# A change to a kernel

A Trainium2 kernel in raw Bass. Each change is traced through the code before it is run; then its result is given, and at the end why.

## The inputs

From the reference program:

~~~python
kernel_name = 'mk_flamingo_gated_d4_seqx_r8_5ed4c8'
~~~

The reference program's inputs, by name, type and shape:

~~~text
x: float32 [16, 128, 256]
ctx_2048: float32 [16, 128, 256]
g_xattn: float32 [4]
g_ffn: float32 [4]
L0_xattn_time_decay: float32 [256]
L0_xattn_time_first: float32 [256]
L0_ffn_input2: float32 [256, 256]
L0_ffn_scale: float32 []
L0_ffn_scale1: float32 []
L1_xattn_Wh: float32 [2, 128, 128]
L1_xattn_wg_w: float32 [256, 256]
L1_xattn_wo_w: float32 [256, 256]
L1_xattn_gn_gamma: float32 [256]
L1_xattn_gn_beta: float32 [256]
L1_ffn_gate_w: float32 [256, 32]
L1_ffn_wg: float32 [32, 256, 96]
L1_ffn_wu: float32 [32, 256, 96]
L1_ffn_wd: float32 [32, 96, 256]
L1_ffn_sg: float32 [256, 192]
L1_ffn_su: float32 [256, 192]
L1_ffn_sd: float32 [192, 256]
L2_ffn_gate_w: float32 [704, 256]
L2_ffn_up_w: float32 [704, 256]
L2_ffn_down_w: float32 [256, 704]
L2_ffn_gate_s: float32 [704]
L2_ffn_up_s: float32 [704]
L2_ffn_down_s: float32 [256]
L3_ffn_gate_w: float32 [1024, 256]
L3_ffn_gate_b: float32 [1024]
L3_ffn_val_w: float32 [1024, 256]
L3_ffn_val_b: float32 [1024]
L3_ffn_out_w: float32 [256, 1024]
L3_ffn_out_b: float32 [256]
~~~

## The kernel

This version passes the check below. Parts that the changes do not touch are left out, as marked.

~~~python
from contextlib import ExitStack
import concourse.bass as bass
from concourse import mybir
B, T, C = 16, 128, 256
P = 128
CH = C // P
GB = 4
NG = B // GB
W = GB * T
EPS = 1e-5
GN_EPS = 1e-3
F32 = mybir.dt.float32
# ... lines 13 to 17 left out
AX = mybir.AxisListType
class Steps:
    def __init__(self, eng, sem, base=0, guard=None):
        self.eng, self.sem, self.base, self.guard, self.n = eng, sem, base, guard, 0
    def on(self, ins):
        self.n += 1
        ins.then_inc(self.sem, 1)
    def __call__(self, ins):
        self.on(ins)
        self.eng.wait_ge(self.sem, self.base + self.n)
        if self.guard:
            self.eng.sem_inc(self.guard, 1)
class Phase:
    def __init__(self, nc, ctx, name):
        self.nc, self.ctx, self.name = nc, ctx, name
# ... lines 33 to 42 left out
    def sem(self, name):
        s = self.ctx.enter_context(self.nc.semaphore(f"{self.name}_{name}"))
        self.sems.append(s.num)
        return s
    def sb(self, name, shape, dt=F32):
        return self.ctx.enter_context(self.nc.sbuf_tensor(f"{self.name}_{name}", shape, dt))
# ... lines 49 to 52 left out
    def __init__(self, ph, stats, eps, scale=1.0):
# ... lines 54 to 59 left out
        step = Steps(dve, self.chain)
# ... lines 61 to 81 left out
def load_phase(nc, ctx, a, g):
    ph = Phase(nc, ctx, "load")
    loaded = ph.sem("loaded")
# ... lines 85 to 88 left out
    with nc.Block() as block:
        @block.sync
        def _(sp):
            sp.dma_start(g.x[:], a["x"].rearrange("b t c -> t b c")).then_inc(loaded, 16)
            sp.dma_start(gates_in[:], a["gates"]).then_inc(loaded, 16)
            sp.dma_start(g.ident[:], a["ident"]).then_inc(loaded, 16)
            sp.wait_ge(loaded, 48)
        @block.scalar
        def _(act):
            act.wait_ge(loaded, 48)
            nc.scalar.activation(g.gates[:], gates_in[:], ACT.Tanh).then_inc(tanh_done, 1)
        @block.vector
        def _(dve):
            dve.wait_ge(loaded, 48)
            nc.vector.tensor_copy(g.ident_bf[:], g.ident[:]).then_inc(bf_done, 1)
# ... lines 104 to 106 left out
def wkv_phase(nc, ctx, a, g):
    ph = Phase(nc, ctx, "wkv")
# ... lines 109 to 119 left out
    sb = ph.sb("sb", [P, 2, CH, W])
# ... lines 121 to 141 left out
    with nc.Block() as block:
# ... lines 143 to 174 left out
        def _(dve):
# ... lines 176 to 180 left out
            nc.vector.tensor_tensor(ch[:, 4], decay_in[:, 1], ch[:, 2], ALU.subtract).then_inc(ch_ready, 1)
# ... lines 182 to 231 left out
def fp8_phase(nc, ctx, a, g):
    ph = Phase(nc, ctx, "fp8")
# ... lines 234 to 244 left out
    psq = [ph.ps(f"q{i}", [P, CH, W], BF16) for i in range(2)]
# ... lines 246 to 261 left out
    with nc.Block() as block:
# ... lines 263 to 293 left out
        def _(act):
            with act.Fori(0, NG // 2) as j:
                for k in range(2):
                    act.wait_ge(qt_made, 2 * j + k + 1)
                    nc.scalar.copy(qt[:, k], psq[k][:]).then_inc(qt_ready, 1)
# ... lines 299 to 316 left out
RH = 2
def retention_scores_phase(nc, ctx, a, g):
    ph = Phase(nc, ctx, "scores")
# ... lines 320 to 344 left out
    v_ready = ph.sem("v_ready")
    w_ready = ph.sem("w_ready")
    s_made = ph.sem("s_made")
    chain = ph.sem("chain")
    c_dram = a["ctx_t"].rearrange("h p (n w) -> n p h w", w=W)
    with nc.Block() as block:
# ... lines 351 to 362 left out
        def _(dve):
            norm.on_vector(nc, dve)
            with dve.Fori(0, NG) as n:
# ... lines 366 to 370 left out
                nc.vector.tensor_copy(g.v[:, bass.ds(n * GB, GB)].rearrange("p b c -> p (b c)"),
                                      ps_b[:].rearrange("p a b -> p (a b)")).then_inc(v_ready, 1)
            dve.wait_ge(s_made, NG)
# ... lines 374 to 378 left out
            dve.wait_ge(v_ready, NG)
        @block.scalar
        def _(act):
            with act.Fori(0, NG) as n:
                act.wait_ge(xt_made, n + 1)
                nc.scalar.copy(xt[:], ps_a[:]).then_inc(xt_ready, 1)
                act.wait_ge(q_made, n + 1)
                nc.scalar.copy(qt[:], ps_b[:]).then_inc(q_ready, 1)
# ... lines 387 to 391 left out
        def _(pe):
            pe.wait_ge(w_loaded, 48)
            def group(j, k, first, last):
# ... lines 395 to 408 left out
                if not (first is True):
                    pe.wait_ge(v_ready, n)
# ... lines 411 to 426 left out
                ins.then_inc(s_made, 1)
# ... lines 428 to 437 left out
def retention_out_phase(nc, ctx, a, g):
    ph = Phase(nc, ctx, "ret")
# ... lines 440 to 447 left out
    pso = [ph.ps(f"o{i}", [P, RH, GB, P]) for i in range(2)]
# ... lines 449 to 462 left out
    with nc.Block() as block:
# ... lines 464 to 469 left out
        def _(act):
            with act.Fori(0, NG // 2) as j:
                for k in range(2):
                    act.wait_ge(o_made, 2 * j + k + 1)
                    dst = o[:, bass.ds((2 * j + k) * GB, GB)].rearrange("p b (h c) -> p h b c", h=RH)
                    nc.scalar.copy(dst, pso[k][:]).then_inc(o_ready, 1)
            with act.Fori(0, NG // 2) as j:
                for k in range(2):
                    act.wait_ge(yt_made, 2 * j + k + 1)
                    nc.scalar.copy(yt[:, k], pso[k][:].rearrange("p h b c -> p h (b c)")).then_inc(yt_ready, 1)
# ... lines 480 to 535 left out
    ph = Phase(nc, ctx, "keep")
    g.v = ph.sb("v", [P, B, C])
    g.w = ph.sb("w", [P, B, C])
    g.at = ph.sb("at", [P, RH, T])
# ... lines 540 to 547 left out
def split_norm(nc, ctx, a, g, name, router):
    ph = Phase(nc, ctx, name)
# ... lines 550 to 558 left out
    if router:
# ... lines 560 to 571 left out
        passed = ph.sem("passed")
# ... lines 573 to 579 left out
    with nc.Block() as block:
# ... lines 581 to 585 left out
        def _(dve):
# ... lines 587 to 594 left out
            with dve.Fori(0, NG // 2) as j:
# ... lines 596 to 599 left out
                if router:
                    step = Steps(dve, chain, per * j)
                    for k in range(2):
                        dve.wait_ge(scores_ready, 2 * j + k + 1)
                        for i in range(GB):
                            dve.sem_inc(passed, 1)
# ... lines 606 to 610 left out
                        for i in range(GB):
                            dve.sem_inc(passed, 1)
# ... lines 613 to 619 left out
                        nc.vector.tensor_tensor(parts[:, k, :, NE + 1:2 * NE + 1], comb[:], comb_high[:],
                                                ALU.subtract).then_inc(parts_ready, 1)
        @block.scalar
        def _(act):
            with act.Fori(0, NG // 2) as j:
                for k in range(2):
                    n = 2 * j + k
                    act.wait_ge(xt_made, n + 1)
                    nc.scalar.copy(xt[:, k], psx[k][:]).then_inc(xt_ready, 1)
                    act.wait_ge(xt_ready, n + 1)
                    nc.scalar.copy(g.xh[:, :, bass.ds(n * W, W)], xt[:, k]).then_inc(high_ready, 1)
                if router:
# ... lines 632 to 635 left out
                    for k in range(2):
                        n = 2 * j + k
                        act.wait_ge(comb_made, n + 1)
                        nc.scalar.copy(g.cbt[:, bass.ds(n * W, W)], psc[k][0:CR, :]).then_inc(comb_ready, 1)
# ... lines 640 to 643 left out
        def _(pool):
            with pool.Fori(0, NG // 2) as j:
                for k in range(2):
                    n = 2 * j + k
                    pool.wait_ge(high_ready, n + 1)
                    for h in range(CH):
                        nc.gpsimd.tensor_tensor(g.xl[:, h, bass.ds(n * W, W)], xt[:, k, h],
                                                g.xh[:, h, bass.ds(n * W, W)], ALU.subtract).then_inc(low_ready, 1)
# ... lines 652 to 678 left out
def gated_ffn(nc, ctx, a, g, name, groups, weights, gate, combine=None, scales=None):
    ph = Phase(nc, ctx, name)
# ... lines 681 to 683 left out
    low = [ph.sb(f"low{i}", [P, most, 3 * C], F32R) for i in range(min(2, len(groups)))]
# ... lines 685 to 692 left out
    loaded = ph.sem("loaded")
# ... lines 694 to 721 left out
    with nc.Block() as block:
# ... lines 723 to 737 left out
        def split_high(act, grp):
            n = groups[grp]
            act.wait_ge(loaded, 16 * (grp + 1))
            if grp >= 2:
                act.wait_ge(down_done, 1 + counts[grp - 1])
            nc.scalar.copy(high[grp % 2][:, 0:n], raw[:, 0:n]).then_inc(high_ready, 1)
        def split_low(pool, grp):
# ... lines 745 to 748 left out
            nc.gpsimd.tensor_tensor(low[grp % 2][:, 0:n], raw[:, 0:n], high[grp % 2][:, 0:n], ALU.subtract).then_inc(
                low_ready, 1)
        @block.scalar
        def _(act):
            split_high(act, 0)
            for grp, n in enumerate(groups):
                if grp + 1 < len(groups):
                    split_high(act, grp + 1)
                with act.Fori(0, CHUNKS) as c:
                    for t in range(n):
# ... lines 759 to 765 left out
                        nc.scalar.copy(hid_h[:, t % 3], hid[:, t % 2]).then_inc(hid_h_ready, 1)
        @block.gpsimd
        def _(pool):
            split_low(pool, 0)
            for grp, n in enumerate(groups):
                if grp + 1 < len(groups):
                    split_low(pool, grp + 1)
                with pool.Fori(0, CHUNKS) as c:
                    for t in range(n):
                        idx = counts[grp] + n * c + t
                        pool.wait_ge(hid_h_ready, idx + 1)
                        nc.gpsimd.tensor_tensor(hid_l[:, t % 3], hid[:, t % 2], hid_h[:, t % 3],
                                                ALU.subtract).then_inc(hid_l_ready, 1)
        @block.vector
        def _(dve):
            nc.vector.engine_nop().then_inc(prod_ready, 1)
            nc.vector.engine_nop().then_inc(x_done, 1)
            nc.vector.engine_nop().then_inc(hid_l_ready, 1)
# ... lines 784 to 788 left out
            for grp, n in enumerate(groups):
# ... lines 790 to 793 left out
                with dve.Fori(0, CHUNKS) as c:
                    for t in range(n):
# ... lines 796 to 804 left out
                        else:
# ... lines 806 to 808 left out
                            nc.vector.engine_nop().then_inc(prod_ready, 1)
# ... lines 810 to 812 left out
                    if scales:
                        wide = down[:].rearrange("p (o c) -> p o c", o=1).to_broadcast([P, GB, C])
                        nc.vector.tensor_tensor(scaled[:], ys, wide, ALU.mult).then_inc(chain, 1)
                        dve.wait_ge(chain, CHUNKS * grp + c + 1)
                        nc.vector.tensor_tensor(xs, scaled[:], xs, ALU.add).then_inc(x_done, 1)
                    else:
                        nc.vector.scalar_tensor_tensor(xs, ys, g.gates[:, gate:gate + 1], xs, ALU.mult,
                                                       ALU.add).then_inc(x_done, 1)
            dve.wait_ge(x_done, 1 + CHUNKS * len(groups))
            with dve.Fori(0, B) as b:
# ... lines 823 to 825 left out
        def _(pe):
            pe.sem_inc(down_done, 1)
            for grp, n in enumerate(groups):
                wh, wl = high[grp % 2], low[grp % 2]
# ... lines 830 to 832 left out
                def up(c, t):
# ... lines 834 to 842 left out
                    for dst, off in ((psg[t % 2], 0), (psu[t % 2], C)):
                        m = 0
                        for h in range(CH):
                            at = slice(off + h * P, off + (h + 1) * P)
                            for wt, xt in ((wh, g.xh), (wl, g.xh), (wh, g.xl)):
                                ins = nc.tensor.matmul(dst[:], wt[:, t, at], xt[:, h, cols], start=(m == 0),
# ... lines 849 to 855 left out
                def down_product(c, t):
# ... lines 857 to 860 left out
                    for i in range(GB):
                        at = slice(i * T, (i + 1) * T)
                        for m, (ht, wt) in enumerate(((hid_h, wh), (hid_h, wl), (hid_l, wh))):
                            ins = nc.tensor.matmul(psy[:, i * C:(i + 1) * C], ht[:, t % 3, at], wt[:, t, 2 * C:3 * C],
# ... lines 865 to 867 left out
                with pe.Fori(0, CHUNKS) as c:
# ... lines 869 to 874 left out
    ph = Phase(nc, ctx, "exp")
# ... lines 876 to 881 left out
        gated_ffn(nc, inner, a, g, "moe", [6, 6, 6, 4, 4], "moe_w", 5, combine="moe_sel")
def swiglu_phase(nc, ctx, a, g):
    ph = Phase(nc, ctx, "swi")
    g.xh = ph.sb("xh", [P, CH, TOK], F32R)
    g.xl = ph.sb("xl", [P, CH, TOK], F32R)
    with ExitStack() as inner:
        split_norm(nc, inner, a, g, "swi_norm", False)
    with ExitStack() as inner:
        gated_ffn(nc, inner, a, g, "ffn", [6], "swi_w", 6, scales=("swi_unit", "swi_down"))
HT = 8
BLK = 32
NBLK = P // BLK
# ... lines 894 to 902 stand in the diff
def pipeline(eng, first, last, count, behind, ahead, body):
    lo = behind + (behind + first) % 2
    rounds = (count - ahead - lo) // 2
    for b in range(first, lo):
        body(b, b % 2)
    with eng.Fori(0, rounds) as j:
        for i in range(2):
            body(2 * j + (lo + i), (lo + i) % 2)
    for b in range(lo + 2 * rounds, last + 1):
        body(b, b % 2)
def within(b):
    return not isinstance(b, int) or 0 <= b < B
def channel_attention_phase(nc, ctx, a, g):
    ph = Phase(nc, ctx, "ca")
    norm = Norm(ph, g.stats, EPS)
    rstd_s = ph.sb("rstd_s", [P, B])
    sel_raw = ph.sb("sel_raw", [P, 2, NGRP, P])
# ... lines 920 to 933 stand in the diff
    qs = [ph.sb(f"qs{i}", [P, NGRP, C], F32R) for i in range(2)]
    qs_max = [ph.sb(f"qs_max{i}", [P, NGRP, C], F32R) for i in range(2)]
    neg_max = ph.sb("neg_max", [P, 2, NGRP, NBLK, BLK], F32R)
# ... lines 937 to 946 stand in the diff
    pso = ph.ps("o", [P, NGRP, C])
    const_loaded = ph.sem("const_loaded")
    k_loaded = [ph.sem(f"k_loaded{i}") for i in range(2)]
    setup = ph.sem("setup")
    const_ready = ph.sem("const_ready")
    passed = ph.sem("passed")
    pool_chain = ph.sem("pool_chain")
# ... lines 954 to 961 stand in the diff
    smax_made = ph.sem("smax_made")
    max_done = ph.sem("max_done")
    rows_made = ph.sem("rows_made")
    qm_ready = ph.sem("qm_ready")
    s_made = ph.sem("s_made")
    prob_ready = ph.sem("prob_ready")
    high_ready = ph.sem("high_ready")
    low_ready = {True: ph.sem("low_by_vector"), False: ph.sem("low_by_pool")}
    av_done = ph.sem("av_done")
    o_ready = ph.sem("o_ready")
    ot_made = ph.sem("ot_made")
# ... lines 973 to 980 stand in the diff
        if n < 0:
            b, n = b - 1, n + NS
        if within(b):
            mine = n in ON_VECTOR
            same = [t for t in range(NS) if (t in ON_VECTOR) == mine]
            eng.wait_ge(low_ready[mine], len(same) * b + same.index(n) + 1)
    def take_low(eng, engine, b, n):
        mine = n in ON_VECTOR
        eng.wait_ge(high_ready, NS * b + n + 1)
        wait(eng, av_done, NS * b + n + 1 - BUFS)
        engine.tensor_tensor(prob_l[:, n % BUFS], prob[:, n % BUFS], prob_h[:, n % BUFS],
                             ALU.subtract).then_inc(low_ready[mine], 1)
    with nc.Block() as block:
        @block.sync
# ... lines 995 to 1076 stand in the diff
                other = (k + 1) % 2
# ... lines 1078 to 1085 stand in the diff
                    grps = slice(2 * pair, 2 * pair + 2)
                    nc.vector.tensor_tensor(qs_max[i][:, grps].rearrange("p g c -> p (g c)"), psq[:, pair],
                                            qs[i][:, grps].rearrange("p g c -> p (g c)"),
# ... lines 1089 to 1096 stand in the diff
                    step(nc.vector.tensor_scalar(q[:], g.x[:, n], norm.mean[:, bass.ds(n, 1)],
                                                 rstd_s[:, bass.ds(n, 1)], ALU.subtract, ALU.mult))
                    wait(dve, qs_made, b + 2)
                    step(nc.vector.tensor_copy(qh[:], q[:]))
# ... lines 1101 to 1125 stand in the diff
                    nc.vector.scalar_tensor_tensor(g.x[:, n], psq[:, 1, 0:C], g.gates[:, 2:3], g.x[:, n], ALU.mult,
                                                   ALU.add).then_inc(x_done, 1)
                for n in range(NS):
                    if within(b + 1):
                        maximum(n)
                    if n == 0 and within(b):
                        add_max(b, k, 1)
                    if n == 1 and within(b + 2):
                        stack_k()
                    if n and within(b) and n - 1 in ON_VECTOR:
                        take_low(dve, nc.vector, b, n - 1)
                    if n == 0 and within(b - 1) and NS - 1 in ON_VECTOR:
                        take_low(dve, nc.vector, b - 1, NS - 1)
                    if n == 3 and within(b + 2):
                        make_q()
                    if n == 4 and within(b - 1):
                        normalise()
                    if n == 6 and within(b + 1):
                        add_max(b + 1, other, 0)
                    if n == 6 and within(b - 1):
                        residual()
                if step.n < NDVE:
                    dve.sem_inc(chain, NDVE - step.n)
            pipeline(dve, -2, B, B, 1, 2, body)
            dve.wait_ge(x_done, B)
            with dve.Fori(0, B) as b:
                nc.vector.bn_stats(g.stats[:, b], g.x[:, b]).then_inc(setup, 1)
            dve.wait_ge(setup, step.n + B)
        @block.scalar
        def _(act):
            def body(b, k):
                def evacuate(pair):
# ... lines 1158 to 1164 stand in the diff
                        act.wait_ge(s_made, NS * b + n + 1)
                        wait_low(act, b, n - BUFS)
                        nc.scalar.activation(prob[:, n % BUFS], pss[:], ACT.Exp).then_inc(prob_ready, 1)
                    if n == NS - 1 and within(b + 2):
                        act.wait_ge(qs_made, b + 3)
                        nc.scalar.copy(qs[k][:].rearrange("p g c -> p (g c)"),
                                       psq[:].rearrange("p a b -> p (a b)")).then_inc(qs_ready, 1)
                    if within(b):
                        act.wait_ge(prob_ready, NS * b + n + 1)
                        wait(act, av_done, NS * b + n + 1 - BUFS)
                        nc.scalar.copy(prob_h[:, n % BUFS], prob[:, n % BUFS]).then_inc(high_ready, 1)
                    if n in (0, 2) and within(b - 1):
                        evacuate(n // 2)
            pipeline(act, -2, B, B, 1, 2, body)
        @block.tensor
        def _(pe):
            pe.wait_ge(const_ready, 1)
            def body(b, k):
                other = (k + 1) % 2
                def stack_q():
                    pe.wait_ge(q_ready, b + 3)
                    wait(pe, qm_ready, 2 * (b + 1) + 1)
                    wait(pe, x_done, b)
                    for grp in range(NGRP):
                        dst = psq[:, grp // 2, (grp % 2) * C:(grp % 2 + 1) * C]
                        nc.tensor.matmul(dst, sel[:, 0, grp], qh[:], start=True, stop=False)
                        ins = nc.tensor.matmul(dst, sel[:, 1, grp], ql[:], start=False, stop=True)
                    ins.then_inc(qs_made, 1)
                def max_rows(batch, pair):
                    pe.wait_ge(max_done, NS * batch + 4 * pair + 4)
                    for grp in (2 * pair, 2 * pair + 1):
                        dst = psq[:, pair, (grp % 2) * C:(grp % 2 + 1) * C]
                        for half in range(2):
                            ins = nc.tensor.matmul(dst, neg_max[:, half, grp].rearrange("p m e -> p (m e)"),
                                                   spread[:, half], start=(half == 0), stop=(half == 1))
                    ins.then_inc(rows_made, 1)
                def scores(n):
                    grp, quarter = n // 2, n % 2
                    if n % 4 == 0:
# ... lines 1204 to 1223 stand in the diff
                def scores_for_max(n):
# ... lines 1225 to 1235 stand in the diff
                def transpose_sums():
                    pe.wait_ge(o_ready, 2 * b)
                    pe.wait_ge(qm_ready, 2 * b + 2) if within(b) else pe.wait_ge(qm_ready, 2 * B)
# ... lines 1239 to 1253 stand in the diff
                        pe.wait_ge(qs_ready, b + 2)
                    max_rows(b, 1)
                for n in range(NS):
                    if within(b):
                        scores(n)
                    if n >= LAG and within(b):
                        values(b, k, n - LAG)
                    if n < LAG and within(b - 1):
                        values(b - 1, other, n + NS - LAG)
                    if within(b + 1):
                        scores_for_max(n)
                    if n == 4 and within(b - 1):
                        transpose_sums()
                    if n == 5 and within(b - 1):
                        transpose_result()
                    if n == 5 and within(b + 1):
                        max_rows(b + 1, 0)
                    if n == 6 and within(b + 2):
                        stack_q()
            pipeline(pe, -2, B, B, 1, 2, body)
HEADS = 16
HC = C // HEADS
HH = P // HC
def causal_attention_phase(nc, ctx, a, g):
    ph = Phase(nc, ctx, "causal")
# ... lines 1279 to 1283 left out
    kin = ph.sb("kin", [P, 2, CH, T])
    vin = ph.sb("vin", [P, 2, C])
# ... lines 1286 to 1293 left out
    rec = ph.sb("rec", [P, HEADS, 1])
    pt = ph.sb("pt", [P, 2, HH, T])
    ot = ph.sb("ot", [P, CH, T])
    out = ph.sb("out", [P, HEADS, HC])
    psq = ph.ps("q", [P, 2, C])
    pss = [ph.ps(f"s{i}", [P, HH, T]) for i in range(2)]
    psp = ph.ps("p", [P, HH, T])
    pso = ph.ps("o", [P, CH, T])
    const_loaded = ph.sem("const_loaded")
    kv_loaded = [ph.sem(f"kv_loaded{i}") for i in range(2)]
    setup = ph.sem("setup")
    const_ready = ph.sem("const_ready")
    passed = ph.sem("passed")
    pool_chain = ph.sem("pool_chain")
# ... lines 1308 to 1311 left out
    s_made = ph.sem("s_made")
# ... lines 1313 to 1322 left out
    NPOOL = HH + 2
    NDVE = 4
    AHEAD = 3
    with nc.Block() as block:
        @block.sync
        def _(sp):
            sp.dma_start(hmask[:], a["causal_hmask"]).then_inc(const_loaded, 16)
            sp.dma_start(tri_in[:], a["causal_tri"]).then_inc(const_loaded, 16)
            k_dram = a["ctx_t"].rearrange("h p (b t) -> b p h t", t=T)
            def load(b, k):
                sp.dma_start(kin[:, k], k_dram[b]).then_inc(kv_loaded[k], 16)
                sp.dma_start(vin[:, k], a["ctx"][b]).then_inc(kv_loaded[k], 16)
            for k in range(2):
                load(k, k)
# ... lines 1337 to 1341 left out
        def _(pool):
            pool.wait_ge(const_loaded, 32)
            pool.wait_ge(const_ready, 1)
            with pool.Fori(0, B // 2) as j:
                step = Steps(pool, pool_chain, 2 * NPOOL * j, guard=passed)
                for k in range(2):
                    pool.wait_ge(kv_loaded[k], 32 * j + 32)
                    pool.wait_ge(o_made, AHEAD + 2 * j + k - 1)
                    pool.sem_inc(passed, 1)
# ... lines 1351 to 1359 left out
                    pool.sem_inc(kv_ready, 1)
        @block.vector
        def _(dve):
# ... lines 1363 to 1365 left out
            dve.wait_ge(const_loaded, 32)
# ... lines 1367 to 1369 left out
            nc.vector.engine_nop().then_inc(const_ready, 1)
            with dve.Fori(0, B // 2) as j:
                step = Steps(dve, chain, 2 * NDVE * j)
                for k in range(2):
                    b = 2 * j + k
                    nc.vector.tensor_scalar(q[:], g.x[:, b], norm.mean[:, bass.ds(b, 1)], rstd_s[:, bass.ds(b, 1)],
                                            ALU.subtract, ALU.mult).then_inc(q_ready, 1)
                    for h in range(CH):
                        dve.wait_ge(s_made, CH * b + h + 1)
                        nc.vector.tensor_reduce(mx[:, h], pss[h][:], AX.X, ALU.max).then_inc(max_done, 1)
                        dve.wait_ge(max_done, CH * b + h + 1)
                        nc.vector.tensor_tensor(s[:, h], pss[h][:], mx[:, h].to_broadcast([P, HH, T]),
                                                ALU.subtract).then_inc(s_ready, 1)
                    for h in range(CH):
                        dve.wait_ge(prob_ready, CH * b + h + 1)
                        nc.vector.tensor_reduce(total[:, h * HH:(h + 1) * HH], prob[:, h], AX.X,
                                                ALU.add).then_inc(total_done, 1)
# ... lines 1387 to 1395 left out
        def _(act):
            with act.Fori(0, B // 2) as j:
                for k in range(2):
                    b = 2 * j + k
                    act.wait_ge(qt_made, b + 1)
                    nc.scalar.copy(qt[:], psq[:, 0].rearrange("p (h t) -> p h t", t=T)).then_inc(qt_ready, 1)
# ... lines 1402 to 1404 left out
                    for h in range(CH):
                        act.wait_ge(pt_made, CH * b + h + 1)
                        nc.scalar.copy(pt[:, h], psp[:]).then_inc(pt_ready, 1)
                    act.wait_ge(o_made, AHEAD + b + 1)
                    nc.scalar.copy(ot[:], pso[:]).then_inc(ot_ready, 1)
        @block.tensor
        def _(pe):
            pe.wait_ge(const_ready, 1)
            pe.sem_inc(o_made, AHEAD)
            with pe.Fori(0, B // 2) as j:
                for k in range(2):
# ... lines 1416 to 1422 left out
                    for h in range(CH):
# ... lines 1424 to 1427 left out
                        ins.then_inc(s_made, 1)
# ... lines 1429 to 1448 left out
def bit_phase(nc, ctx, a, g):
    ph = Phase(nc, ctx, "bit")
# ... lines 1451 to 1499 left out
    NDVE = 17
    with nc.Block() as block:
# ... lines 1502 to 1519 left out
        def _(dve):
# ... lines 1521 to 1523 left out
            for n in range(3):
# ... lines 1525 to 1532 left out
                nc.vector.tensor_scalar(wq[n][:], w[:], MAGIC_ROUND, None, ALU.subtract).then_inc(w_free, 1)
                dve.wait_ge(w_free, n + 1)
            nc.vector.engine_nop().then_inc(w_ready, 1)
# ... lines 1536 to 1544 left out
            with dve.Fori(0, B // 2) as j:
# ... lines 1546 to 1552 left out
                for k in range(2):
# ... lines 1554 to 1557 left out
                    nc.vector.scalar_tensor_tensor(pre[:, k], ps_g[:], sx[:, k, 2:3], bias[0][:], ALU.mult,
                                                   ALU.add).then_inc(pre_ready, 1)
# ... lines 1560 to 1563 left out
                for k in range(2):
# ... lines 1565 to 1568 left out
                    nc.vector.scalar_tensor_tensor(g.x[:, b], y[:, k], g.gates[:, 7:8], g.x[:, b], ALU.mult,
                                                   ALU.add).then_inc(x_ready, 1)
        @block.scalar
        def _(act):
            with act.Fori(0, B // 2) as j:
                for k in range(2):
                    act.wait_ge(qt_made, 2 * j + k + 1)
                    nc.scalar.copy(qxt[:, k], ps_q[:]).then_inc(qt_ready, 1)
# ... lines 1577 to 1580 left out
                for k in range(2):
                    b = 2 * j + k
                    act.wait_ge(ht_made, b + 1)
                    nc.scalar.copy(qht[:, k], ps_t[:]).then_inc(ht_ready, 1)
# ... lines 1585 to 1622 left out
        ins = nc.tensor.transpose(ps_t[:, i], qh[:, k, i * P:(i + 1) * P], g.ident_bf[:])
# ... lines 1624 to 1628 left out
        ins = nc.tensor.matmul(ps_y[:], qht[:, k, i], out_w[:, i], start=(i == 0), stop=(i == HB - 1))
    ins.then_inc(y_made, 1)
def store_phase(nc, ctx, a, g):
    ph = Phase(nc, ctx, "store")
# ... lines 1633 to 1644 left out
def program(nc, a, out, phases=None):
    g = Shared()
    g.out = out
    with ExitStack() as outer:
# ... lines 1649 to 1652 left out
        g.ident = whole.sb("ident", [P, P])
# ... lines 1654 to 1657 left out
def lay_out(x, ctx_2048, g_xattn, g_ffn, **w):
    import numpy as np
    def rows(v):
        return np.ascontiguousarray(np.broadcast_to(np.asarray(v).reshape(1, -1), (P, np.asarray(v).size)))
    def halves(v):
        return np.ascontiguousarray(np.asarray(v).reshape(CH, P).T)
    a = {}
    a["x"] = np.ascontiguousarray(x)
    a["gates"] = rows(np.concatenate([g_xattn, g_ffn]))
    a["ident"] = np.eye(P, dtype=np.float32)
    a["ctx_t"] = np.ascontiguousarray(np.transpose(np.asarray(ctx_2048), (2, 0, 1)).reshape(CH, P, B * T))
    a["decay"] = np.ascontiguousarray(np.stack([halves(w["L0_xattn_time_decay"]), halves(w["L0_xattn_time_first"])], 1))
    def contraction(m):
        m = np.asarray(m)
        return np.ascontiguousarray(m.reshape(-1, P, m.shape[1]).transpose(1, 0, 2))
    a["fp8_w"] = contraction(w["L0_ffn_input2"])
    a["fp8_scales"] = rows(np.stack([w["L0_ffn_scale"], w["L0_ffn_scale1"]]))
    a["ret_wh"] = np.ascontiguousarray(np.transpose(np.asarray(w["L1_xattn_Wh"]), (1, 0, 2)))
    a["ret_wg"] = contraction(w["L1_xattn_wg_w"])
    a["ret_wo"] = contraction(w["L1_xattn_wo_w"])
    a["ret_gamma"] = rows(w["L1_xattn_gn_gamma"])
    a["ret_beta"] = rows(w["L1_xattn_gn_beta"])
    idx = np.arange(T)
    age = idx[:, None] - idx[None, :]
    gam = 1.0 - 2.0 ** (-5.0 - np.arange(RH))
    d = np.where(age >= 0, gam[:, None, None] ** -age.astype(np.float64), 0.0)
    d = d / np.sqrt(d.sum(-1))[:, None, :] / np.sqrt(C // RH)
    a["ret_mask"] = np.ascontiguousarray(d.transpose(2, 0, 1).astype(np.float32))
    def gated(gate, up, down, tiles):
        out = np.zeros((tiles, P, 3 * C), np.float32)
        for n, m in enumerate((gate, up)):
            wide = np.zeros((C, tiles * P), np.float32)
            wide[:, :m.shape[1]] = m
            out[:, :, n * C:(n + 1) * C] = wide.reshape(CH, P, tiles, P).transpose(2, 1, 0, 3).reshape(tiles, P, C)
        tall = np.zeros((tiles * P, C), np.float32)
        tall[:down.shape[0]] = down
        out[:, :, 2 * C:] = tall.reshape(tiles, P, C)
        return out
    def side_by_side(experts, shared):
        return np.concatenate([np.transpose(np.asarray(experts), (1, 0, 2)).reshape(C, NE * FE), np.asarray(shared)], 1)
# ... lines 1698 to 1700 left out
    a["moe_w"] = gated(side_by_side(w["L1_ffn_wg"], w["L1_ffn_sg"]), side_by_side(w["L1_ffn_wu"], w["L1_ffn_su"]),
                       np.concatenate([np.asarray(w["L1_ffn_wd"]).reshape(NE * FE, C), np.asarray(w["L1_ffn_sd"])]),
                       tiles)
    owner = np.minimum(np.arange(tiles * P) // FE, NE)
    one = (np.arange(NE + 1)[:, None] == owner[None, :]).astype(np.float32)
    a["moe_sel"] = np.concatenate([one, one])
    inter = w["L2_ffn_gate_w"].shape[0]
    tiles = -(-inter // P)
    a["swi_w"] = gated(np.asarray(w["L2_ffn_gate_w"]).T, np.asarray(w["L2_ffn_up_w"]).T,
                       np.asarray(w["L2_ffn_down_w"]).T, tiles)
    unit = np.zeros((2, tiles * P), np.float32)
    unit[0, :inter], unit[1, :inter] = w["L2_ffn_gate_s"], w["L2_ffn_up_s"]
    a["swi_unit"] = np.ascontiguousarray(unit.reshape(2, tiles, P).transpose(2, 0, 1))
    a["swi_down"] = rows(w["L2_ffn_down_s"])
    ctx = np.asarray(ctx_2048)
    kst = np.zeros((B, NBLK, BLK // HT, HT, NGRP, C), np.float32)
# ... lines 1717 to 1724 stand in the diff
        for m in range(NBLK):
            for c in range(HT):
                sel[tok[grp, m, c], 0, grp, m, 0:2, c] = 1.0
                sel[tok[grp, m, c], 1, grp, m, 2, c] = 1.0
# ... lines 1729 to 1735 stand in the diff
    a["causal_tri"] = np.ascontiguousarray(np.repeat(tri[:, None], 4, 1))
    a["bit_gate_w"] = contraction(np.asarray(w["L3_ffn_gate_w"]).T).reshape(P, -1)
    a["bit_val_w"] = contraction(np.asarray(w["L3_ffn_val_w"]).T).reshape(P, -1)
    a["bit_out_w"] = contraction(np.asarray(w["L3_ffn_out_w"]).T).reshape(P, -1)
    a["bit_gate_b"] = rows(w["L3_ffn_gate_b"])
    a["bit_val_b"] = rows(w["L3_ffn_val_b"])
    a["bit_out_b"] = rows(w["L3_ffn_out_b"])
    return a
def kernel(**inputs):
    import numpy as np
    from concourse import bacc
    from concourse.bass_utils import run_bass_kernel_spmd
# ... lines 1748 to 1755 left out
~~~

## The check

Each version is built for the chip and then run in the instruction-level simulator with its race detector on. The run must end, and the outputs must be finite and agree with the reference within bounds. A version can fail by a data race, a semaphore race, a deadlock, NaN or inf, wrong values, a read of memory that it has not written, or a refusal by the build. The simulator fills memory that was never written with NaN and refuses most reads of bytes that still belong to an earlier tile.

## Change 1, to the kernel above

~~~diff
--- before.py
+++ after.py
@@ -894,9 +894,9 @@
 NGRP = T // BLK
 MAXROW = 3 * HT
 SB = C // BLK
-VC = NBLK * HT + NBLK
+VC = (NBLK + 1) * 2 * HT
 NS = 2 * NGRP
-ON_VECTOR = (0, 2, 3, 5, 7)
+ON_VECTOR = (1, 4, 6)
 def wait(eng, sem, value):
     if not isinstance(value, int) or value > 0:
         eng.wait_ge(sem, value)
@@ -920,14 +920,13 @@
     sel = ph.sb("sel", [P, 2, NGRP, P], F32R)
     spread = ph.sb("spread", [P, 2, C], F32R)
     pick = ph.sb("pick", [P, 2])
-    jmask = ph.sb("jmask", [P, NBLK])
     kin = ph.sb("kin", [P, 2, NGRP, C])
     khi = ph.sb("khi", [P, NGRP, C], F32R)
-    kst = ph.sb("kst", [P, NGRP, C], F32R)
-    kbd = [ph.sb(f"kbd{i}", [P, NGRP, SB, NBLK, BLK], F32R) for i in range(2)]
-    vin = ph.sb("vin", [P, 2, SB * NGRP, HT])
-    vparts = ph.sb("vparts", [P, 2, SB * NGRP, HT], F32R)
-    vbd = [ph.sb(f"vbd{i}", [P, SB * NGRP, 2, VC], F32R) for i in range(2)]
+    kst = ph.sb("kst", [P, 2, NGRP, C], F32R)
+    kbd = [ph.sb(f"kbd{i}", [P, NGRP, NBLK, C], F32R) for i in range(2)]
+    vin = ph.sb("vin", [P, 2, HT, SB * NGRP])
+    vparts = ph.sb("vparts", [P, 2, 2, HT, SB * NGRP], F32R)
+    vbd = [ph.sb(f"vbd{i}", [P, NBLK + 1, 2, HT, SB * NGRP], F32R) for i in range(2)]
     q = ph.sb("q", [P, C])
     qh = ph.sb("qh", [P, C], F32R)
     ql = ph.sb("ql", [P, C], F32R)
@@ -937,10 +936,10 @@
     prob = ph.sb("prob", [P, 4, 4 * C])
     prob_h = ph.sb("prob_h", [P, 4, 4 * C], F32R)
     prob_l = ph.sb("prob_l", [P, 4, 4 * C], F32R)
-    osb = ph.sb("osb", [2 * VC, NGRP, C])
-    rec = ph.sb("rec", [P, 2, NGRP, NBLK, 1])
-    vals = ph.sb("vals", [P, 2, NGRP, NBLK, HT])
-    at = ph.sb("at", [P, 2, NGRP, NBLK, HT])
+    osb = ph.sb("osb", [VC, NGRP, C])
+    rec = ph.sb("rec", [P, 2 * NGRP, NBLK])
+    vals = ph.sb("vals", [P, 2 * NGRP, NBLK, HT])
+    at = ph.sb("at", [P, 2 * NGRP, NBLK, HT])
     psq = ph.ps("q", [P, 2, 2 * C])
     psm = ph.ps("m", [P, 4 * C])
     pss = ph.ps("s", [P, 4 * C])
@@ -954,8 +953,9 @@
     chain = ph.sem("chain")
     khi_ready = ph.sem("khi_ready")
     kst_ready = ph.sem("kst_ready")
-    kbd_ready = ph.sem("kbd_ready")
-    v_ready = ph.sem("v_ready")
+    kbd_ready = [[ph.sem(f"kbd_ready{i}{pair}") for pair in range(2)] for i in range(2)]
+    vparts_ready = ph.sem("vparts_ready")
+    vbd_ready = [ph.sem(f"vbd_ready{i}") for i in range(2)]
     q_ready = ph.sem("q_ready")
     qs_made = ph.sem("qs_made")
     qs_ready = ph.sem("qs_ready")
@@ -973,8 +973,7 @@
     at_ready = ph.sem("at_ready")
     xt_made = ph.sem("xt_made")
     x_done = ph.sem("x_done")
-    NPOOL = 2 + 2 * NBLK
-    NDVE = 9
+    NDVE = 6
     BUFS = 4
     LAG = 3
     def wait_low(eng, b, n):
@@ -995,82 +994,74 @@
         def _(sp):
             sp.dma_start(sel_raw[:], a["ca_sel"]).then_inc(const_loaded, 16)
             sp.dma_start(pick[:], a["ca_pick"]).then_inc(const_loaded, 16)
-            sp.dma_start(jmask[:], a["ca_jmask"]).then_inc(const_loaded, 16)
             def load(b, k):
                 sp.dma_start(kin[:, k], a["ca_k"][b]).then_inc(k_loaded[k], 16)
                 sp.dma_start(vin[:, k], a["ca_v"][b]).then_inc(k_loaded[k], 16)
-            for k in range(2):
-                load(k, k)
-            with sp.Fori(1, B // 2) as j:
-                for k in range(2):
-                    sp.wait_ge(kst_ready, 2 * j + k - 1)
-                    sp.wait_ge(v_ready, 2 * j + k - 1)
-                    load(2 * j + k, k)
+            load(0, 0)
+            sp.wait_ge(const_ready, 1)
+            def body(b, k):
+                other = (k + 1) % 2
+                if within(b + 3):
+                    wait(sp, kst_ready, b + 2)
+                    wait(sp, vparts_ready, b + 2)
+                    load(b + 3, other)
+                def block_k(pair):
+                    sp.wait_ge(kst_ready, b + 3)
+                    wait(sp, s_made, NS * b + 4 * pair + 4)
+                    for m in range(NBLK):
+                        rows, grps = slice(BLK * m, BLK * (m + 1)), slice(2 * pair, 2 * pair + 2)
+                        sp.dma_start(kbd[k][rows, grps, m].bitcast(F32), kst[rows, k, grps].bitcast(F32)).then_inc(kbd_ready[k][pair], 16)
+                if within(b + 2):
+                    block_k(0)
+                if within(b + 1):
+                    sp.wait_ge(vparts_ready, b + 2)
+                    wait(sp, av_done, NS * (b - 1) + NS)
+                    for m in range(NBLK):
+                        rows = slice(BLK * m, BLK * (m + 1))
+                        sp.dma_start(vbd[other][rows, m].bitcast(F32), vparts[rows, other].bitcast(F32)).then_inc(vbd_ready[other], 16)
+                if within(b + 2):
+                    block_k(1)
+            body(-3, 1)
+            pipeline(sp, -2, B, B, 1, 3, body)
         @block.gpsimd
         def _(pool):
-            pool.wait_ge(const_loaded, 48)
-            pool.wait_ge(const_ready, 1)
+            pool.wait_ge(const_loaded, 32)
             def body(b, k):
-                step = Steps(pool, pool_chain, NPOOL * (b + 2), guard=passed)
-                def loaded(n, i):
-                    pool.wait_ge(k_loaded[i], 16 * (n - i) + 32)
-                if within(b + 2):
-                    loaded(b + 2, k)
-                    wait(pool, kst_ready, b + 2)
-                    pool.sem_inc(passed, 1)
-                    nc.gpsimd.tensor_scalar(khi[:], kin[:, k], pick[:, 1:2], 1.0, ALU.mult, ALU.mult).then_inc(
-                        khi_ready, 1)
-                def block_k(grp):
-                    if within(b + 2):
-                        wait(pool, s_made, NS * b + 2 * grp + 2)
-                        pool.wait_ge(kst_ready, b + 3)
-                        pool.sem_inc(passed, 1)
-                        src = kst[:, grp].rearrange("p (s e) -> p s e", e=BLK)
-                        for m in range(NBLK):
-                            ins = nc.gpsimd.tensor_scalar(kbd[k][:, grp, :, m], src, jmask[:, m:m + 1], 1.0, ALU.mult,
-                                                          ALU.mult)
-                        ins.then_inc(kbd_ready, 1)
-                def block_v():
-                    if within(b + 1):
-                        i = (k + 1) % 2
-                        loaded(b + 1, i)
-                        pool.sem_inc(passed, 1)
-                        step(nc.gpsimd.tensor_scalar(vparts[:, 0], vin[:, i], 1.0, 0.0, ALU.mult, ALU.add))
-                        step(nc.gpsimd.tensor_tensor(vparts[:, 1], vin[:, i], vparts[:, 0], ALU.subtract))
-                        wait(pool, av_done, NS * (b - 1) + NS)
-                        pool.sem_inc(passed, 1)
-                        for t in range(2):
-                            for m in range(NBLK):
-                                rows = slice(BLK * m, BLK * (m + 1))
-                                step(nc.gpsimd.tensor_scalar(vbd[i][rows, :, t, HT * m:HT * (m + 1)],
-                                                             vparts[rows, t], 1.0, 0.0, ALU.mult, ALU.add))
-                        pool.sem_inc(v_ready, 1)
                 for n in range(NS):
                     if within(b) and n not in ON_VECTOR:
                         take_low(pool, nc.gpsimd, b, n)
-                    if n == 2:
-                        block_v()
-                    if n % 2:
-                        block_k(n // 2)
-                if step.n < NPOOL:
-                    pool.sem_inc(pool_chain, NPOOL - step.n)
+                    if n == 0 and within(b + 2):
+                        pool.wait_ge(k_loaded[k], 16 * (b + 2 - k) + 32)
+                        wait(pool, kst_ready, b + 2)
+                        pool.sem_inc(passed, 1)
+                        nc.gpsimd.tensor_scalar(khi[:], kin[:, k], pick[:, 1:2], 1.0, ALU.mult, ALU.mult).then_inc(
+                            khi_ready, 1)
+                    if n == 1 and within(b + 2):
+                        if not isinstance(b, int) or b >= 0:
+                            pool.wait_ge(vbd_ready[k], 32 * (b - k) + 64)
+                        pool.sem_inc(passed, 1)
+                        nc.gpsimd.tensor_scalar(vparts[:, k, 0], vin[:, k], 1.0, 0.0, ALU.mult, ALU.add).then_inc(
+                            pool_chain, 1)
+                        pool.wait_ge(pool_chain, b + 3)
+                        nc.gpsimd.tensor_tensor(vparts[:, k, 1], vin[:, k], vparts[:, k, 0], ALU.subtract).then_inc(
+                            vparts_ready, 1)
             pipeline(pool, -2, B, B, 1, 2, body)
         @block.vector
         def _(dve):
             norm.on_vector(nc, dve)
             step = Steps(dve, setup)
             step(nc.vector.tensor_scalar(rstd_s[:], norm.rstd[:], float(HT) ** -0.5, None, ALU.mult))
-            dve.wait_ge(const_loaded, 48)
+            dve.wait_ge(const_loaded, 32)
             step(nc.vector.tensor_copy(sel[:], sel_raw[:]))
             step(nc.vector.memset(spread[:].bitcast(F32), 0.0))
             for h in range(2):
                 step(nc.vector.tensor_copy(spread[:, h, h * P:(h + 1) * P], g.ident[:]))
             step(nc.vector.memset(neg_max[:].bitcast(F32), 0.0))
             for i in range(2):
+                step(nc.vector.memset(kbd[i][:].bitcast(F32), 0.0))
                 step(nc.vector.memset(vbd[i][:].bitcast(F32), 0.0))
                 for m in range(NBLK):
-                    col = NBLK * HT + m
-                    step(nc.vector.memset(vbd[i][BLK * m:BLK * (m + 1), :, 0, col:col + 1].bitcast(F32), 1.0))
+                    step(nc.vector.memset(vbd[i][BLK * m:BLK * (m + 1), NBLK, 0, m].bitcast(F32), 1.0))
             nc.vector.engine_nop().then_inc(const_ready, 1)
             def body(b, k):
                 step = Steps(dve, chain, NDVE * (b + 2))
@@ -1078,8 +1069,8 @@
                 def maximum(n):
                     grp, half = n // 2, n % 2
                     dve.wait_ge(smax_made, NS * (b + 1) + n + 1)
-                    view = psm[:].rearrange("p (s m e) -> p m s e", m=NBLK, e=BLK)
-                    nc.vector.tensor_reduce(neg_max[:, half, grp, :, MAXROW:MAXROW + 1], view, AX.XY, ALU.max,
+                    view = psm[:].rearrange("p (m c) -> p m c", m=NBLK)
+                    nc.vector.tensor_reduce(neg_max[:, half, grp, :, MAXROW:MAXROW + 1], view, AX.X, ALU.max,
                                             negate=True).then_inc(max_done, 1)
                 def add_max(batch, i, pair):
                     dve.wait_ge(rows_made, 2 * batch + pair + 1)
@@ -1089,8 +1080,10 @@
                                             ALU.add).then_inc(qm_ready, 1)
                 def stack_k():
                     dve.wait_ge(khi_ready, b + 3)
-                    wait(dve, kbd_ready, NGRP * (b + 2))
-                    nc.vector.scalar_tensor_tensor(kst[:], kin[:, k], pick[:, 0:1], khi[:], ALU.mult,
+                    if not isinstance(b, int) or b >= 0:
+                        for pair in range(2):
+                            dve.wait_ge(kbd_ready[k][pair], 32 * (b - k) + 64)
+                    nc.vector.scalar_tensor_tensor(kst[:, k], kin[:, k], pick[:, 0:1], khi[:], ALU.mult,
                                                    ALU.add).then_inc(kst_ready, 1)
                 def make_q():
                     n = b + 2
@@ -1101,25 +1094,13 @@
                     nc.vector.tensor_tensor(ql[:], q[:], qh[:], ALU.subtract).then_inc(q_ready, 1)
                 def normalise():
                     dve.wait_ge(ot_made, b)
-                    ot = psq[:, :, 0:NGRP * 2 * VC].rearrange("p h (g t n) -> p h g t n", g=NGRP, t=2)
-                    for half in range(2):
-                        step.on(nc.vector.reciprocal(rec[:, half].rearrange("p g m o -> p g (m o)"),
-                                                     ot[:, half, :, 0, NBLK * HT:VC]))
-                    for half in range(2):
-                        low = vals[:, half].rearrange("p g m c -> p g (m c)")
-                        step.on(nc.vector.tensor_copy(low, ot[:, half, :, 1, 0:NBLK * HT]))
-                    step(nc.vector.engine_nop())
-                    for half in range(2):
-                        low = vals[:, half].rearrange("p g m c -> p g (m c)")
-                        ins = nc.vector.tensor_tensor(low, ot[:, half, :, 0, 0:NBLK * HT], low, ALU.add)
-                        if half:
-                            step(ins)
-                        else:
-                            step.on(ins)
-                    nc.vector.tensor_tensor(at[:].rearrange("p h g m c -> p (h g) m c"),
-                                            vals[:].rearrange("p h g m c -> p (h g) m c"),
-                                            rec[:].rearrange("p h g m o -> p (h g) m o").to_broadcast(
-                                                [P, 2 * NGRP, NBLK, HT]), ALU.mult).then_inc(at_ready, 1)
+                    ot = psq[:].rearrange("p h (g n) -> p (h g) n", g=NGRP)[:, :, 0:VC].rearrange(
+                        "p u (m t c) -> p u m t c", t=2, c=HT)
+                    step.on(nc.vector.reciprocal(rec[:], ot[:, :, NBLK, 0, 0:NBLK]))
+                    step(nc.vector.tensor_copy(vals[:], ot[:, :, 0:NBLK, 1]))
+                    step(nc.vector.tensor_tensor(vals[:], ot[:, :, 0:NBLK, 0], vals[:], ALU.add))
+                    nc.vector.tensor_tensor(at[:], vals[:], rec[:].rearrange("p u (m o) -> p u m o", o=1).to_broadcast(
+                        [P, 2 * NGRP, NBLK, HT]), ALU.mult).then_inc(at_ready, 1)
                 def residual():
                     n = b - 1
                     dve.wait_ge(xt_made, b)
@@ -1158,7 +1139,7 @@
                     act.wait_ge(av_done, NS * (b - 1) + 4 * pair + 4)
                     if not isinstance(b, int) or b >= 2:
                         act.wait_ge(ot_made, b - 1)
-                    nc.scalar.copy(osb[:, 2 * pair:2 * pair + 2], pso[0:2 * VC, 2 * pair:2 * pair + 2]).then_inc(
+                    nc.scalar.copy(osb[:, 2 * pair:2 * pair + 2], pso[0:VC, 2 * pair:2 * pair + 2]).then_inc(
                         o_ready, 1)
                 for n in range(NS):
                     if within(b):
@@ -1204,20 +1185,23 @@
                         pe.wait_ge(qm_ready, 2 * b + n // 4 + 1)
                     wait(pe, prob_ready, NS * b + n)
                     for s in range(4):
-                        lhs = kbd[k][:, grp, 4 * quarter + s].rearrange("p m e -> p (m e)")
+                        blk = 4 * quarter + s
+                        lhs = kbd[k][:, grp].rearrange("p m (e s) -> p (m e) s", s=SB)[:, :, blk]
                         ins = nc.tensor.matmul(pss[:, s * C:(s + 1) * C], lhs, qs_max[k][:, grp], start=True,
                                                stop=True)
                     ins.then_inc(s_made, 1)
                 def values(batch, i, n):
                     grp, quarter = n // 2, n % 2
                     wait_low(pe, batch, n)
+                    if n == 0:
+                        pe.wait_ge(vbd_ready[i], 32 * (batch - i) + 64)
                     if n % 4 == 0:
                         wait(pe, o_ready, 2 * (batch - 1) + n // 4 + 1)
                     for s in range(4):
                         blk = 4 * quarter + s
-                        lhs = vbd[i][:, blk * NGRP + grp].rearrange("p t n -> p (t n)")
+                        lhs = vbd[i][:].rearrange("p m t c u -> p (m t c) u")[:, :, blk * NGRP + grp]
                         for part in (prob_h, prob_l):
-                            ins = nc.tensor.matmul(pso[0:2 * VC, grp], lhs, part[:, n % BUFS, s * C:(s + 1) * C],
+                            ins = nc.tensor.matmul(pso[0:VC, grp], lhs, part[:, n % BUFS, s * C:(s + 1) * C],
                                                    start=(blk == 0 and part is prob_h),
                                                    stop=(blk == SB - 1 and part is prob_l))
                     ins.then_inc(av_done, 1)
@@ -1225,11 +1209,11 @@
                     grp, half = n // 2, n % 2
                     if n == 0:
                         pe.wait_ge(qs_ready, b + 2)
-                    if half == 0:
-                        pe.wait_ge(kbd_ready, NGRP * (b + 1) + grp + 1)
+                    if n % 4 == 0:
+                        pe.wait_ge(kbd_ready[other][n // 4], 32 * (b + 1 - other) + 64)
                     wait(pe, max_done, NS * (b + 1) + n)
                     for s in range(2):
-                        rhs = kbd[other][:, grp, 4 * s:4 * s + 4].rearrange("p s m e -> p (s m e)")
+                        rhs = kbd[other][:, grp, 2 * s:2 * s + 2].rearrange("p m c -> p (m c)")
                         ins = nc.tensor.matmul(psm[:, s * 2 * C:(s + 1) * 2 * C],
                                                qs[other][:, grp, half * P:(half + 1) * P], rhs, start=True, stop=True)
                     ins.then_inc(smax_made, 1)
@@ -1239,15 +1223,14 @@
                     pe.sem_inc(passed, 1)
                     for half in range(2):
                         for grp in range(NGRP):
-                            ins = nc.tensor.transpose(psq[:, half, grp * 2 * VC:(grp + 1) * 2 * VC],
-                                                      osb[:, grp, half * P:(half + 1) * P],
-                                                      g.ident[0:2 * VC, 0:2 * VC])
+                            ins = nc.tensor.transpose(psq[:, half, grp * P:grp * P + VC],
+                                                      osb[:, grp, half * P:(half + 1) * P], g.ident[0:VC, 0:VC])
                     ins.then_inc(ot_made, 1)
                 def transpose_result():
                     pe.wait_ge(at_ready, b)
                     for half in range(2):
                         ins = nc.tensor.transpose(psq[:, 1, half * P:(half + 1) * P],
-                                                  at[:, half].rearrange("p g m c -> p (g m c)"), g.ident[:])
+                                                  at[:, half * NGRP:(half + 1) * NGRP].rearrange("p u m c -> p (u m c)"), g.ident[:])
                     ins.then_inc(xt_made, 1)
                 if within(b):
                     if within(b + 1):
@@ -1717,8 +1700,8 @@
     kst[:, :, 0:3] = ctx.reshape(B, NGRP, NBLK, HT, C).transpose(0, 2, 3, 1, 4)[:, :, None]
     kst[:, :, 3, 0] = 1.0
     a["ca_k"] = kst.reshape(B, P, NGRP, C)
-    vst = ctx.reshape(B, NGRP, NBLK, HT, SB, BLK).transpose(0, 2, 5, 4, 1, 3)
-    a["ca_v"] = np.ascontiguousarray(vst.reshape(B, P, SB * NGRP, HT))
+    vst = ctx.reshape(B, NGRP, NBLK, HT, BLK, SB).transpose(0, 2, 4, 3, 5, 1)
+    a["ca_v"] = np.ascontiguousarray(vst.reshape(B, P, HT, SB * NGRP))
     tok = np.arange(T).reshape(NGRP, NBLK, HT)
     sel = np.zeros((P, 2, NGRP, NBLK, BLK // HT, HT), np.float32)
     for grp in range(NGRP):
@@ -1729,7 +1712,6 @@
     a["ca_sel"] = sel.reshape(P, 2, NGRP, P)
     part = np.arange(P) % BLK // HT
     a["ca_pick"] = np.stack([part == 1, 1 - 2 * (part == 1)], 1).astype(np.float32)
-    a["ca_jmask"] = (np.arange(P)[:, None] // BLK == np.arange(NBLK)[None, :]).astype(np.float32)
     a["ctx"] = np.ascontiguousarray(ctx)
     a["causal_hmask"] = (np.arange(P)[:, None] // HC == np.arange(HH)[None, :]).astype(np.float32)
     tri = np.where(np.arange(T)[None, :] > np.arange(T)[:, None], -1e30, 0.0).astype(np.float32)
~~~

### Trace

1. Hunks in order.
   - Constants: `VC` goes from 36 to (4+1)·2·8 = 80. `ON_VECTOR` becomes (1, 4, 6).
   - SBUF: `jmask` is removed, `kst` and `vparts` gain a slot dimension, and `kbd`, `vin`, `vbd`, `osb`, `rec`, `vals` and `at` are reshaped.
   - Semaphores: `kbd_ready` becomes 2×2 semaphores, `v_ready` becomes `vparts_ready` plus `vbd_ready[2]`, and `NPOOL` goes. `NDVE` becomes 6.
   - SP: the block copies become DMAs, under `load(0, 0)`, `body(-3, 1)` and a pipeline from -2.
   - Pool: keeps `take_low`, `khi` and `vparts`. `const_loaded` waits fall to 32.
   - DVE: memsets of `kbd` and `vbd`, the maximum view, the waits of `stack_k`, and `normalise`.
   - ACT: `osb` takes 80 partitions.
   - PE: strided weights, and new waits in `values`, `scores_for_max` and the transposes.
   - Host: `ca_v` order changes and `ca_jmask` goes.

2. Constants and takers. Pool now takes n = 0, 2, 3, 5, 7 and DVE takes 1, 4, 6. `same.index(n)` counts within the owning list, so for n = 5 of batch b `low_by_pool` must reach 5b + 4, its fourth increment in that batch. DVE takes n - 1 in step n, and 7 is not in its list, so no call crosses a batch. The counts match.

3. Space. The named buffers of this phase sum to 169,088 bytes per partition: among them `kbd` 32,768, `vbd` 20,480, the three `prob` buffers 49,152, `kst` 8,192 and `vparts` 4,096. `g.x` adds 16,384, and the remaining shared buffers printed are small. That is well below the roughly 208 KiB that the Trainium skill's SBUF page gives as usable. The sizes of norm and of a few unseen buffers are left out.

4. Block DMAs for k. `block_k(pair)` issues 4 DMAs, each `[32, 2, 256]` on both sides, so one semaphore `kbd_ready[k][pair]` gains 64 per batch of that parity. PE waits `32 * (b + 1 - other) + 64`: batch 0 gives 64, batch 2 gives 128, batch 15 gives 32·14+64 = 512 = 8·64. The destination's zero background comes from `memset(kbd[i]...)`, each waited by `step`, before `const_ready`, and SP waits for `const_ready`. Overwriting batch b's `kbd[k]` waits for `s_made` at NS·b + 4·pair + 4, the last score of that pair. The earlier maximum scores of batch b precede those scores on PE, whose matmuls complete in program order. This place holds.

5. Reuse of `kst[:, k]`. `stack_k` for batch b+2 waits both pairs at `32 * (b - k) + 64`: b = 0 gives 64 and b = 3, k = 1 gives 128, all DMAs of batch b. Reads of the old stack are finished.

6. Value DMAs. Four per batch on `vbd_ready[other]`, 64 again. They wait `vparts_ready` at b+2 and `av_done` at NS·b, which covers batch b-1, the previous user of that slot. Pool rewrites `vparts[:, k]` after `32 * (b - k) + 64`, batch b's copies. The ones stand in block index NBLK, which the DMAs (m = 0..3) never touch. No reader is early.

7. Does the new SP order deadlock? In body b, SP waits on `s_made` for batch b, while PE body b needs `kbd` of batch b+1, issued in SP body b-1. `vbd` of batch b, needed at PE n = 3 of body b, was also issued in SP body b-1, behind `av_done` at NS·(b-1), and PE reaches that in body b-1 at n = 2. The order of `load(b + 3)` before `block_k(0)` waits only for `kst_ready` b+2, produced in DVE body b-1. No cycle shows.

8. Normalise. `psq[:]` splits into 8 units of 128 columns, of which 80 are used. Views are `[P, 8, 5, 2, 8]`; `rec` `[P,8,4]` meets `ot[:, :, 4, 0, 0:4]`. The add has one PSUM tensor input and one from SBUF, which the PSUM page allows. Steps are `q`, `qh`, reciprocal, copy, add: 5, not 6. Does 6 break a wait? `if step.n < NDVE: dve.sem_inc(chain, NDVE - step.n)` adds the missing 1, so bases stay at 6(b+2).

9. Strided weights. `"p m (e s) -> p (m e) s"` merges m stride 256 with e stride 8, since 32·8 = 256. The weight for block s then picks columns e·8+s, and `vst` is laid out `BLK, SB` in the same order. Row index e and block s agree on both sides. 80 output rows fit in 128.

10. First loads. SP runs:
   - `load(0, 0)`, two DMAs into `kin[:, 0]` and `vin[:, 0]`, each adding 16 to `k_loaded[0]`;
   - `sp.wait_ge(const_ready, 1)`;
   - `body(-3, 1)`, with `other = (1 + 1) % 2` = 0. `within(b + 3)` is `within(0)`, true. Both `wait` calls carry -1 and emit nothing. `load(b + 3, other)` is therefore `load(0, 0)` again.
   
   `body(-2, 0)` then gives `load(1, 1)`, and `body(-1, 1)` gives `load(2, 0)`. Batch 0 is loaded twice. In `body(-3, 1)`, `within(-1)` and `within(-2)` are false, so the duplicate load is all that it does.

11. Is the second load ordered with the first, or with its readers? `const_ready` comes from DVE, which waits `const_loaded` at 32 and its own setup steps, never `k_loaded[0]`. SP itself has no wait on `k_loaded[0]`. The DMA page of the Trainium skill states that two DMAs through one engine or queue are not ordered in their writes, and only the completion semaphore orders them. The second pair therefore writes the bytes of the first with nothing between.

12. The readers. Pool at b = -2 waits `k_loaded[0]` at `16 * (b + 2 - k) + 32` = 32 and no longer waits for `const_ready`. The first pair supplies 32 while DVE is still in norm and the large memsets. Pool then reads `kin[:, 0]` for `khi` and, at n = 1, `vin[:, 0]`, while SP issues the second write after `const_ready` with no wait on those reads. DVE's `stack_k` read of `kin[:, 0]` comes after its `const_ready` increment and is equally unordered with that DMA.

13. Later counts. For batch 2 Pool waits 64. The duplicate pair already brings `k_loaded[0]` to 64, so the wait passes before `load(2, 0)` lands. Every even batch from 2 on is a load ahead. The wait at 32 can also be met by a mixture of the two pairs, a semaphore-race aspect of the same fault. The bytes of the duplicate are identical, so batch 0 alone would not give wrong values, yet the accesses remain unordered.

14. Weighing. Steps 2 to 9 close. Steps 10 to 13 leave one certain fault on every schedule: `kin[:, 0]` is rewritten by a DMA ordered neither with the first load nor with the readers. The overlapping write is met when the second load starts, before its own completion increments can confuse the waits. The expected report is a data race on `kin`, with a semaphore race on `k_loaded[0]` as the runner-up.

Verdict before the run: it fails with a data race (chance of passing: 5 in 100).

### Result

The version failed with a data race.

~~~text
RaceCondition: Single-core race (core 0)
WRITE(ca_kin) without proper synchronization with prior op READ(ca_kin) which is DVE instruction #760, but this WRITE is only synchronized with DVE instructions through #759. The current op is SDMA packets on HWDGE queue of SP (qSPDynamicHW) engines 0,1,2,3,4,5,6,7,8,9,10,11,12,13,14,15 (#35 on engine 0).
Prior Instruction I-4715 : DVE TensorScalarPtr wait:S[ca_khi_ready]>=1 out=[dt.float32r@ca_kst_set:[[2048, 128], [1, 1024]]] in=[dt.float32@ca_kin_set:[[2048, 128], [1, 1024]], dt.float32@ca_pick_set:[[2, 128], [1, 1]], dt.float32r@ca_khi_set:[[1024, 128], [1, 1024]]] op0=AluOpType.mult reverse0=False op1=AluOpType.add reverse1=False apply_transpose=False is_tensor_scalar_addr=False is_scalar_tensor_tensor=True is_tensor_tensor_scan=False negate_second_output=False  update:S[ca_kst_ready]++1
Current Instruction I-4219 :  SP DMACopy wait:S[ca_const_ready]>=1 out=[dt.float32@ca_kin_set:[[2048, 128], [1, 1024]]] in=[dt.float32@in_ca_k_set:[[1024, 128], [1, 1024]]] queue=qSPDynamicHW mode=Copy oob_is_err=True cce_op=AluOpType.bypass single_packet=False ant_dge_precooked=True  update:S[ca_k_loaded0]+=16
~~~

## Trying a fix

Steps 10 and 12 found this: I-4219, waiting only for `ca_const_ready` >= 1, is the repeated `kin` load from `body(-3, 1)`. I-4715 (DVE #760) is the `stack_k` read, and SP is synchronized only through #759. Removing `body(-3, 1)` keeps the early load and restores the counts.

~~~diff
--- before.py
+++ after.py
@@ -1022,5 +1022,4 @@
                 if within(b + 2):
                     block_k(1)
-            body(-3, 1)
             pipeline(sp, -2, B, B, 1, 3, body)
         @block.gpsimd
~~~

Batch 0 is then loaded once, `body(-2, 0)` loads batch 1, and `load(2, 0)` waits for `kst_ready` and `vparts_ready` at 1. `k_loaded[0]` reaches 32 per even batch, matching Pool's waits. The removed body issued nothing else, so the block copies keep their order. The remaining risk is a fault that this early race hid, in the strided views, the block copies or the reduced `NDVE`; their waits and counts close on recounting. Chance of passing: 88 in 100.

The patched version passed the check.

The run confirms that loading batch 0 once clears the race and that nothing behind it fails the check; the patched version was not run on a chip. The patch cures the fault: the line removed issued only the repeated load. It adds no wait, keeps the first load ahead of `const_ready` and every other part of the change, and gives up nothing. The printed code shows no second place with this slip.

## Why change 1 failed

A DMA that rewrites a buffer must be ordered after the buffer's earlier write and after its last reads; the check's message reports the missing order with one of those reads. Before the change each slot was loaded once by hand, and the loop began at batch 2 behind `kst_ready` and `v_ready`, which follow those reads.

The duplicate's bytes are identical, but its counts could let Pool's wait for batch 2 pass early, so stale data is possible on a chip (not run).

The trace in hindsight. Steps 10 to 12 decided it, and the result settles the doubt that step 14 left between the two reports. Step 3 is false in "sum to 169,088": the printed buffers of the phase sum to 169,160 bytes, 72 more, which is what `pick` (8) and `rstd_s` (64) take together. The space conclusion stands. Step 7 is false in "waits only for `kst_ready` b+2": the load also has `wait(sp, vparts_ready, b + 2)`, which Pool meets in its body b-1, so its conclusion of no cycle stands. Step 1 is false where it lists new waits in the transposes: the diff changes their shapes and slices, not their waits. The second fault, in step 13, is absent from the patched version: one load per batch brings `k_loaded[0]` to 32 for batch 0 and to 64 only with batch 2.

To carry over. When a prefetching loop gets an extra prologue call, expand its first calls with real indices and check that no load written by hand before it is issued again; a duplicate issued without a wait on the buffer's earlier accesses races with them, and one that the later waits do not count lets waits on its completion semaphore pass early.
